# A change to a kernel

A Trainium2 kernel in raw Bass. Each change is traced through the code before it is run; then its result is given, and at the end why.

## The inputs

The reference program's inputs, by name, type and shape:

~~~text
L0_attn_x: float32 [2, 1024, 256]
L0_attn_Wq: float32 [256, 256]
L0_attn_bq: float32 [256]
L0_attn_Bq: float32 [16, 256]
L0_attn_Aq: float32 [256, 16]
L0_attn_Wk: float32 [256, 256]
L0_attn_bk: float32 [256]
L0_attn_Bk: float32 [16, 256]
L0_attn_Ak: float32 [256, 16]
L0_attn_Wv: float32 [256, 256]
L0_attn_bv: float32 [256]
L0_attn_Bv: float32 [16, 256]
L0_attn_Av: float32 [256, 16]
L0_attn_Wo: float32 [256, 256]
L0_attn_bo: float32 [256]
L0_attn_Bo: float32 [16, 256]
L0_attn_Ao: float32 [256, 16]
L0_ffn_W_q: float32 [256, 128]
L0_ffn_keys: float32 [2, 64, 64]
L0_ffn_down_embed: float32 [512, 256]
L0_ffn_up_embed: float32 [512, 256]
L0_ffn_gate_w: float32 [256, 1024]
L0_ffn_up_w: float32 [256, 1024]
L0_ffn_down_w: float32 [1024, 256]
~~~

## The kernel

This version passes the check below. Parts that the changes do not touch are left out, as marked.

~~~python
from contextlib import ExitStack
import concourse.bass as bass
from concourse import mybir
F32 = mybir.dt.float32
F32R = mybir.dt.float32r
ALU = mybir.AluOpType
ACT = mybir.ActivationFunctionType
AXIS_X = mybir.AxisListType.X
ds = bass.ds
P = 128
BATCH, SEQ, DIM = 2, 1024, 256
TOKENS = BATCH * SEQ
KT = DIM // P
TILES = TOKENS // P
JT = SEQ // P
CHUNK = 512
CHUNKS = TOKENS // CHUNK
CT = CHUNK // P
# ... lines 19 to 21 left out
INTER, EXPERTS, KEYS, RETRIEVAL, TOP = 1024, 512, 64, 128, 8
GRID_ROWS = EXPERTS // KEYS
FT = INTER // P
ET = EXPERTS // P
UNITS = FT + ET
EPS = 1e-5
HALF_INTER = INTER // 2
def product3(pe, out, w, x):
    last = len(w) - 1
    for k, ((w_hi, w_lo), (x_hi, x_lo)) in enumerate(zip(w, x)):
        pe.matmul(out, w_hi, x_hi, start=(k == 0), stop=False)
        pe.matmul(out, w_lo, x_hi, start=False, stop=False)
        done = pe.matmul(out, w_hi, x_lo, start=False, stop=(k == last))
    return done
# ... lines 36 to 43 stand in the diff
        self.mean = sb("norm_mean", [P, TILES], F32)
        self.var = sb("norm_var", [P, TILES], F32)
        self.rstd = sb("norm_rstd", [P, TILES], F32)
        self.xn = sb("norm_xn", [P, 2, PAIR_TILES, DIM], F32)
class Norm:
    def __init__(self, name, sem, space, halves):
        self.xhi, self.xlo = halves
        self.work, self.mean, self.var, self.rstd, self.xn = space.work, space.mean, space.var, space.rstd, space.xn
# ... lines 52 to 59 stand in the diff
        hi = self.xhi[:, :, :, :].rearrange("p k b s -> p k (b s)")
# ... lines 61 to 68 stand in the diff
    even_mean, odd_mean = some(stats[:, :, 1]), some(stats[:, :, 4])
    even_m2, odd_m2 = some(stats[:, :, 2]), some(stats[:, :, 5])
    work = [some(n.work[:, i, :]) for i in range(4)]
    done = batch * 7
    v.tensor_tensor(work[0], even_mean, odd_mean, ALU.add).then_inc(n.var_done, 1)
    v.tensor_tensor(work[1], even_mean, odd_mean, ALU.subtract).then_inc(n.var_done, 1)
    v.tensor_tensor(work[2], even_m2, odd_m2, ALU.add).then_inc(n.var_done, 1)
    v.wait_ge(n.var_done, done + 3)
    v.tensor_scalar(some(n.mean[:, :]), work[0], 0.5, None, ALU.mult).then_inc(n.var_done, 1)
    v.tensor_tensor(work[3], work[1], work[1], ALU.mult).then_inc(n.var_done, 1)
    v.wait_ge(n.var_done, done + 5)
    v.tensor_scalar(work[0], work[3], 0.25, EPS, ALU.mult, ALU.add).then_inc(n.var_done, 1)
    v.wait_ge(n.var_done, done + 6)
    v.scalar_tensor_tensor(out=some(n.var[:, :]), in0=work[2], scalar=1.0 / DIM, in1=work[0],
                           op0=ALU.mult, op1=ALU.add).then_inc(n.var_done, 1)
def deviations_on_gpsimd(pool, n, minus_half, some, batch):
    pool.wait_ge(n.var_done, (batch + 1) * 7)
    pool.tensor_tensor(some(n.rstd[:, :]), some(n.var[:, :]), some(minus_half), ALU.pow).then_inc(n.rstd_done, 1)
def normalize_on_vector(v, n, x_sb, q, tiles, batch):
    v.wait_ge(n.rstd_done, batch + 1)
    if q >= 2:
        v.wait_ge(n.turned, q - 1)
    for i, t in enumerate(tiles):
        v.tensor_scalar(n.xn[:, q % 2, i, :], x_sb[:, t, :], n.mean[:, t:t + 1], n.rstd[:, t:t + 1],
                        ALU.subtract, ALU.mult).then_inc(n.xn_done, 1)
def turn_on_tensor(pe, n, q, bank, ident):
    pe.wait_ge(n.xn_done, (q + 1) * PAIR_TILES)
# ... lines 96 to 100 left out
def by_halves(bank):
    return bank.rearrange("p (k i s) -> p k i s", k=KT, i=PAIR_TILES)
def by_features(bank):
    return bank.rearrange("p (k s) -> p k s", k=KT)
# ... lines 105 to 111 stand in the diff
        self.hi, self.lo = {"gate": wide[0], "up": wide[1]}, {"gate": wide[2], "up": wide[3]}
        self.late = [[block.rearrange("p (i x) -> p i x", i=JT // 2) for block in pair]
                     for pair in (blocks[4:6], blocks[6:8])]
        self.raw_in = {piece: sem(f"ffn_{piece}_in") for piece in self.PIECES}
        self.hi_done, self.lo_done = sem("ffn_weights_hi"), sem("ffn_weights_lo")
        self.lo_done_on_vector = sem("ffn_weights_lo_on_vector")
# ... lines 118 to 127 left out
    def views(self, piece):
# ... lines 129 to 131 left out
        w, half = piece[:-1], int(piece[-1])
        at = slice(half * HALF_INTER, (half + 1) * HALF_INTER)
        return self.hi[w][:, :, at], self.lo[w][:, :, at]
    def fetch(self, sp, dram, piece, raw):
        if not piece.startswith("late"):
            w, half = piece[:-1], int(piece[-1])
# ... lines 138 to 147 left out
    def load(self, sp, dram, piece):
        if piece.startswith("late") and int(piece[4:]) >= 2:
            sp.wait_ge(self.lo_done, self.order_on_gpsimd(f"late{int(piece[4:]) - 2}") + 1)
        self.fetch(sp, dram, piece, self.raw[piece]).then_inc(self.raw_in[piece], 16)
# ... lines 152 to 158 left out
    def load_again(self, sp, dram, i, places):
        if i >= 2:
            sp.wait_ge(self.again_lo, i - 1)
        self.fetch(sp, dram, self.AGAIN[i], self.raw_again(i, places)).then_inc(self.again_in[i % 2], 16)
    def round_again(self, act, i, places):
        act.wait_ge(self.again_in[i % 2], (i // 2 + 1) * 16)
        act.activation(self.views(self.AGAIN[i])[0], self.raw_again(i, places), ACT.Copy).then_inc(self.again_hi, 1)
    def subtract_again(self, pool, i, places):
        hi, lo = self.views(self.AGAIN[i])
        pool.wait_ge(self.again_hi, i + 1)
        pool.tensor_tensor(lo, self.raw_again(i, places), hi.bitcast(F32), ALU.subtract).then_inc(self.again_lo, 1)
    def round_on_scalar(self, act, piece):
        act.wait_ge(self.raw_in[piece], 16)
        act.activation(self.views(piece)[0], self.raw[piece], ACT.Copy).then_inc(self.hi_done, 1)
# ... lines 173 to 185 stand in the diff
    def __init__(self, nc, scope, sem, space):
        flat = space[:, :, :, :].rearrange("p a j d -> p (a j d)")
# ... lines 188 to 193 left out
        self.hi = {p: scope.enter_context(nc.sbuf_tensor(f"w{p}_hi", [P, KT, DIM], F32R)) for p in "qkv"}
        self.lo = {p: scope.enter_context(nc.sbuf_tensor(f"w{p}_lo", [P, KT, DIM], F32R)) for p in "qkv"}
        self.raw_in = sem("proj_weights_in")
        self.update_ready, self.whole_done = sem("proj_update_ready"), sem("proj_whole_done")
        self.hi_done, self.lo_done = sem("proj_w_hi_done"), sem("proj_w_lo_done")
    def load(self, sp, dram):
        for p in "qkv":
            sp.dma_start(self.whole[p], dram[f"w{p}_t"].rearrange("(k p) o -> p k o", p=P)
                         ).then_inc(self.raw_in, 16)
            sp.dma_start(self.lora_b[p], dram[f"lora_b{p}"]).then_inc(self.raw_in, 16)
            sp.dma_start(self.lora_a[p], dram[f"lora_a{p}_t"]).then_inc(self.raw_in, 16)
# ... lines 205 to 217 left out
    def round_on_scalar(self, act, i):
        p = "qkv"[i]
        act.wait_ge(self.whole_done, i + 1)
        act.activation(self.hi[p][:, :, :], self.whole[p], ACT.Copy).then_inc(self.hi_done, 1)
# ... lines 222 to 226 left out
    def split(self, p, at):
        return [(self.hi[p][:, k, at], self.lo[p][:, k, at]) for k in range(KT)]
class OutputProjection:
# ... lines 230 to 240 left out
    def load(self, sp, dram):
        sp.dma_start(self.w[:, :, :], dram["wo_t"].rearrange("(k p) o -> p k o", p=P)).then_inc(self.raw_in, 16)
        sp.dma_start(self.lora_b[:, :], dram["lora_bo"]).then_inc(self.raw_in, 16)
        sp.dma_start(self.lora_a[:, :], dram["lora_ao_t"]).then_inc(self.raw_in, 16)
# ... lines 245 to 249 left out
    def turn_on_tensor(self, pe, r, bank, attn_out, ident):
        for k in range(KT):
            for i in range(PAIR_TILES):
                b, j = divmod(2 * r + i, JT)
                at = (k * PAIR_TILES + i) * P
                turn = pe.transpose(bank[:, at:at + P], attn_out[:, k * BATCH + b, j, :], ident)
# ... lines 256 to 264 left out
class FfnSpace:
# ... lines 266 to 271 left out
            self.routes = sb("routes", [P, JT, 2, 2, KEYS])
            self.sums = sb("sums", [P, 2, 2, GRID_ROWS, KEYS])
            self.full = sb("full", [P, 2, KT, PAIR_TILES, P])
# ... lines 275 to 294 left out
        self.full_done, self.rows_done = sem_of(f"{name}_full_done"), sem_of(f"{name}_rows_done")
        self.rows_out = sem_of(f"{name}_rows_out")
    def routes_of(self, q):
        b, j = divmod(2 * q, JT)
        return self.routes[:, j:j + 2, b, :, :]
def routing_rows(pe, s, q, bank, weights_of):
    w = KEYS * 2
    for i in range(PAIR_TILES):
        for k in range(KT):
            rows = pe.matmul(bank[:, i * w:(i + 1) * w], s.full[:, q % 2, k, i, :], weights_of(i, k),
                             start=(k == 0), stop=(k == KT - 1))
    rows.then_inc(s.rows_done, 1)
class LastMix:
# ... lines 308 to 311 left out
    def turn_on_tensor(self, pe, bank, ident):
        pe.wait_ge(self.mixed_out, GROUPS)
        for qt in range(JT // 2):
            turn = pe.transpose(bank[:, qt * P:(qt + 1) * P], self.mixed[:, qt * P:(qt + 1) * P], ident)
# ... lines 316 to 332 left out
def ffn_block(block, sem_of, dram, keep, weights, layer, norm, space, raw=None, proj=None, project=None, last=None):
    first = layer == 0
    x_sb, ident = keep["x"], keep["ident"]
# ... lines 336 to 338 left out
    PIECES = weights.PIECES
    def sem(n):
        return sem_of(f"{name}_{n}")
    n, s = norm, space
    hi, lo = weights.hi, weights.lo
    routes, sums, full, out_rows, tanh, gated = s.routes, s.sums, s.full, s.out_rows, s.tanh, s.gated
# ... lines 345 to 347 left out
    gate_ps, up_ps, mix_ps, out_ps = s.gate_ps, s.up_ps, s.mix_ps, s.out_ps
    full_done, rows_done, rows_out = s.full_done, s.rows_done, s.rows_out
    if first:
# ... lines 351 to 357 stand in the diff
                  [out_rows[:, i, :] for i in range(2)])
    ones_set = sem("ones_set")
    scored, route_exp, scaled, grid_done = sem("scored"), sem("route_exp"), sem("scaled"), sem("grid_done")
    blended, clip_done, mix_turned = sem("blended"), sem("clip_done"), sem("mix_turned")
    gate_ready, up_ready = sem("gate_ready"), sem("up_ready")
    tanh_done, gated_done, hidden_done = sem("tanh_done"), sem("gated_done"), sem("hidden_done")
# ... lines 364 to 376 stand in the diff
    def pair_beside(u, later):
        return PAIR_AT.index(u - later) if not first and u - later in PAIR_AT else None
    def pair_bank(p, second):
        return (up_ps if p == 1 else mix_ps)[:, second, :]
    def pair_tiles(a, p):
        return a[:, JT + 2 * p:JT + 2 * p + 2]
# ... lines 383 to 402 stand in the diff
        c, place = divmod(u, UNITS)
        if first and c and 0 <= place - at < 2:
            return JT + 2 * (c - 1) + place - at
        return None
# ... lines 407 to 425 stand in the diff
            proj.load_biases(sp, dram)
        else:
            out_tiles = dram["out"].rearrange("(t p) d -> p t d", p=P)
            for c in range(CHUNKS):
                sp.wait_ge(x_updated, (c + 1) * CT)
                sp.dma_start(out_tiles[:, c * CT:(c + 1) * CT, :], x_sb[:, c * CT:(c + 1) * CT, :]
                             ).then_inc(stored, 16)
            sp.wait_ge(stored, CHUNKS * 16)
# ... lines 434 to 452 stand in the diff
                pe.wait_ge(last.group_out, 2 * GROUPS)
                pe.wait_ge(n.lo_done, JT // 2 - 1)
            elif p == 1:
                pe.wait_ge(hidden_done, PAIR_AT[1] - 1)
            else:
                pe.wait_ge(x_updated, (p - 1) * CT)
            project.turn_on_tensor(pe, JT // 2 + p, pair_bank(p, 0), last.attn_out, ident[:, :]
                                   ).then_inc(project.turned, 1)
        def output_product(p):
            pe.wait_ge(project.columns_done, p + 1)
            if p == 0:
                pe.wait_ge(n.lo_done, JT // 2)
            elif p == 1:
                pe.wait_ge(hidden_done, PAIR_AT[1])
# ... lines 467 to 483 left out
        def up_bank_free(u):
            c, m = divmod(u, UNITS)
            if u < 2:
                return
# ... lines 488 to 494 stand in the diff
                pe.wait_ge((n.lo_done, rows_out)[m], JT // 2 + 2)
            else:
                pe.wait_ge(hidden_done, u - 4)
        def mix_bank_free(u):
            c, e = u // UNITS, u % UNITS - FT
            if e == 0:
# ... lines 501 to 508 stand in the diff
                pe.wait_ge(x_updated, c * CT)
                if first and c == CHUNKS - 1:
                    pe.wait_ge(raw.whole_done, 3)
        def gate(u):
# ... lines 513 to 529 stand in the diff
            product3(pe, gate_ps[:, u % 2, :], gate_weight(m), n.tokens(c)).then_inc(gate_ready, 1)
        def up(u):
            c, m = divmod(u, UNITS)
            if first and c == 0 and m == 0:
                weights.wait_split(pe, "up0")
            elif first and c == 0 and m == FT // 2:
                weights.wait_split(pe, "up1")
            up_bank_free(u)
            product3(pe, up_ps[:, u % 2, :], up_weight(m), n.tokens(c)).then_inc(up_ready, 1)
# ... lines 539 to 545 left out
        def down(u):
            c, m = divmod(u, UNITS)
            piece = (m if m < FT else m - FT + 12) // 2
            if first and c == 0 and m % 2 == 0:
                weights.wait_split(pe, f"late{piece}")
# ... lines 551 to 558 stand in the diff
                at = slice(m % 2 * DIM + k * P, m % 2 * DIM + (k + 1) * P)
                w_hi, w_lo = weights.late_hi(piece)[:, at], weights.late_lo(piece)[:, at]
# ... lines 561 to 565 left out
        def turn_out(c):
            pe.wait_ge(out_copied, (c + 1) * KT)
            pe.wait_ge(hidden_done, (c + 1) * UNITS)
# ... lines 569 to 574 left out
        pe.wait_ge(keep["ident_done"], 2)
        if first:
            pe.wait_ge(wq_in, 16)
            pe.wait_ge(keys_in, 16)
            fold_ps = gate_ps[:, 0, :].rearrange("p (k t h y) -> p k t h y", k=KT, t=2, h=2)
            for half in range(2):
                for k in range(KT):
                    for t in range(2):
                        fold = pe.matmul(fold_ps[:, k, t, half, :], wq_rows[:, half, k * P:(k + 1) * P],
                                         keys_sb[:, t, :], start=True, stop=True)
# ... lines 585 to 594 stand in the diff
                pe.wait_ge(rows_out, JT // 2 - 1)
                last.turn_on_tensor(pe, out_ps[:, 0, :], ident[:, :])
            if pair_beside(u, 0) is not None:
# ... lines 598 to 613 stand in the diff
                    pe.wait_ge(x_updated, 3 * CT)
                if i == 2:
                    pe.wait_ge(raw.whole_done, 1)
                raw.update_on_tensor(pe, i, mix_ps[:, i % 2, :])
            if u >= DOWN_LAG:
# ... lines 619 to 624 stand in the diff
                pair_rows(pair_beside(u, 2))
        if first:
            for m in range(2):
                if m == 0:
                    pe.wait_ge(hidden_done, (CHUNKS - 1) * UNITS + FT)
                    pe.wait_ge(n.lo_done, JT + 2 * (CHUNKS - 1))
# ... lines 631 to 637 left out
        turn_out(CHUNKS - 1)
    @block.scalar
# ... lines 640 to 654 stand in the diff
            act.activation(s.routes_of(JT // 2 + p),
                           pair_bank(p, 1)[:, 0:4 * KEYS].rearrange("p (i h k) -> p i h k", i=PAIR_TILES, h=2),
                           ACT.Copy).then_inc(rows_out, 1)
# ... lines 658 to 670 left out
        def round_hidden(u):
            act.wait_ge(hidden_done, u + 1)
# ... lines 673 to 676 left out
        def copy_out(c):
            act.wait_ge(down_done, (c + 1) * UNITS)
            if c:
                act.wait_ge(out_turned, c)
# ... lines 681 to 696 stand in the diff
            gate_tanh(u)
            if u == 0 and not first:
                last.copy_on_scalar(act, out_ps[:, 0, :])
# ... lines 700 to 704 left out
            if pair_beside(u, 0) is not None:
# ... lines 706 to 720 stand in the diff
                copy_out(u // UNITS - 1)
# ... lines 722 to 730 left out
    def _(pool):
        def split(piece):
            weights.subtract(pool, piece)
# ... lines 734 to 750 left out
        if first:
            pool.memset(ident[:, :], 0.0).then_inc(ident_zero, 1)
            pool.memset(keep["minus_half"][:, :], -0.5).then_inc(keep["ident_done"], 1)
            pool.wait_ge(ident_zero, 1)
            pool.affine_select(out=ident[:, :], in_=ident[:, :], compare_op=ALU.not_equal, fill=1.0, base=0,
                               pattern=[[-1, P]], channel_multiplier=1).then_inc(keep["ident_done"], 1)
            pool.wait_ge(keep["ident_done"], 2)
# ... lines 758 to 776 stand in the diff
                elif i in (6, 7):
                    clip(c, i - 6)
            p = pair_beside(u, 0)
# ... lines 780 to 784 left out
    def _(v):
        stats = keep["stats"]
        def statistics(t):
# ... lines 788 to 803 stand in the diff
            v.wait_ge(project.out_ready, p + 1)
# ... lines 805 to 808 left out
            v.wait_ge(keep["stats_done"], 2 * TILES + t + 2)
# ... lines 810 to 812 left out
        def pair_sums(c, jp, h):
            v.tensor_tensor(sums[:, jp, h, :, :],
                            r(c, jp)[:, 0, h, 0:GRID_ROWS].unsqueeze(2).broadcast_to([P, GRID_ROWS, KEYS]),
                            r(c, jp)[:, 1, h, :].unsqueeze(1).broadcast_to([P, GRID_ROWS, KEYS]),
# ... lines 817 to 825 stand in the diff
                    v.max(best[:, jp, b, h, :], r(c, jp)[:, b, h, :]).then_inc(scored, 1)
# ... lines 827 to 831 left out
            v.tensor_tensor(expo[:, jp, :, :, :].rearrange("p b h k -> p (b h) k"),
                            r(c, jp).rearrange("p b h k -> p (b h) k"),
                            best[:, jp, :, :, 0:1].rearrange("p b h o -> p (b h) o").broadcast_to([P, 4, KEYS]),
                            ALU.subtract).then_inc(scored, 1)
# ... lines 836 to 874 left out
        def unit(u):
# ... lines 876 to 891 left out
            v.tensor_tensor(hidden[:, u % HIDDEN_RING, :].rearrange("p (j i h) -> p j i h", j=2, h=2),
                            gated[:, :].rearrange("p (j i h) -> p j i h", j=2, h=2),
                            mix_ps[:, e % 2, :].rearrange("p (j h i) -> p j i h", j=2, h=2),
                            ALU.mult).then_inc(hidden_done, 1)
        def update(c):
            v.wait_ge(out_turned, c + 1)
            for tt in range(CT):
                v.scalar_tensor_tensor(out=x_sb[:, c * CT + tt, :],
                                       in0=mix_ps[:, tt // 2, tt % 2 * DIM:(tt % 2 + 1) * DIM], scalar=0.25,
                                       in1=x_sb[:, c * CT + tt, :], op0=ALU.mult, op1=ALU.add
                                       ).then_inc(x_updated, 1)
            if first:
# ... lines 904 to 935 stand in the diff
        for u in range(UNITS_ALL):
# ... lines 937 to 944 stand in the diff
                normalize(XN_AT[u])
# ... lines 946 to 952 stand in the diff
                normalize(JT // 2 + pair_beside(u, 1))
            if pair_beside(u, 2) is not None:
                low_parts(JT // 2 + pair_beside(u, 2))
# ... lines 956 to 968 left out
SLOTS = 4
# ... lines 970 to 975 left out
LAST = CHUNKS - 1
# ... lines 977 to 984 left out
class Projections:
    def __init__(self, sb, sem, raw, norm, blocks, v_rows):
        self.raw, self.norm, self.v_rows = raw, norm, v_rows
        by_features = [block.rearrange("p (k s) -> p k s", k=KT) for block in blocks]
# ... lines 989 to 992 left out
        self.ready, self.hi_done, self.lo_done = sem("proj_ready"), sem("proj_hi_done"), sem("proj_lo_done")
        self.rows_done, self.rows_out = sem("proj_rows_done"), sem("proj_rows_out")
# ... lines 995 to 1011 left out
    def round_on_scalar(self, act, m, bank):
        p, f, _ = self.what(m)
        if m == 0:
            act.wait_ge(self.bias_in, 32)
        act.wait_ge(self.ready, m + 1)
        act.activation(self.halves(m)[0], bank, ACT.Identity, bias=self.bias[p][:, f:f + 1]).then_inc(self.hi_done, 1)
# ... lines 1018 to 1041 left out
class Stacks:
# ... lines 1043 to 1045 left out
    def load_part(self, queue, proj, g, p, i):
        stack, hi, lo = {"q": self.q, "k": self.k}[p], proj.hi[p][batch_of(g)], proj.lo[p][batch_of(g)]
        part = {"q": (hi, hi, lo), "k": (hi, lo, hi)}[p][i]
# ... lines 1049 to 1052 left out
    def load(self, queue, proj, g, only="qk"):
        for p in only:
            for i in range(3):
                self.load_part(queue, proj, g, p, i)
def attention_block(nc, block, sem, dram, keep, attn, proj, norm, halves, weights, project, later, later_space):
# ... lines 1058 to 1094 left out
    with ExitStack() as scope:
# ... lines 1096 to 1143 left out
        mix_ps, out_ps = later_space.mix_ps, later_space.out_ps
        full, full_done = later_space.full, later_space.full_done
        rows_done, rows_out = later_space.rows_done, later_space.rows_out
# ... lines 1147 to 1151 left out
        def _(sp):
# ... lines 1153 to 1173 left out
            sp.wait_ge(proj.rows_done, TILES)
# ... lines 1175 to 1178 left out
            for g in range(GROUPS - 1):
# ... lines 1180 to 1182 left out
                if g + SLOTS < GROUPS:
                    sp.wait_ge(ring_in, element(g, SCORES - 1) + 1)
# ... lines 1185 to 1191 stand in the diff
                pool.memset(values[s][:, :, :, :], 0.0).then_inc(v_set, 1)
                pool.wait_ge(v_set, 2 * s + 1)
# ... lines 1194 to 1196 left out
            def load_values(g):
# ... lines 1198 to 1202 left out
                pool.wait_ge(proj.rows_out, (batch_of(g) + 1) * JT // 2)
# ... lines 1204 to 1257 left out
        def _(pe):
            ident = attn["ident"]
            def max_pair(g, m, j):
                qt, half, s = m // 2, m % 2, g % SLOTS
# ... lines 1262 to 1282 left out
            def turn_out(g):
                out = ring_slot(out_turn_element(g))
                pe.wait_ge(mixed_out, g + 1)
                for qt in range(KEY_TILES // 2):
                    turn = pe.transpose(out[:, qt * P:(qt + 1) * P], mixed[:, qt * P:(qt + 1) * P], ident)
                turn.then_inc(ring_in, 1)
            def score(g, i):
                kt, half, j, s = i // 4, i // 2 % 2, i % 2, g % SLOTS
# ... lines 1291 to 1358 left out
                turn_on_tensor(pe, norm, JT + 2 * LAST + q, front_bank("turn", q), ident)
# ... lines 1360 to 1408 left out
        def _(act):
# ... lines 1410 to 1416 left out
            def exponential(g, i):
                kt, half, j = i // 4, i // 2 % 2, i % 2
# ... lines 1419 to 1440 left out
            def high_parts(q):
                act.wait_ge(norm.turned, JT + 2 * LAST + q + 1)
                act.activation(norm.along(norm.xhi, LAST * CT + 2 * q), by_features(front_bank("turn", q)), ACT.Copy
                               ).then_inc(norm.hi_done, 1)
# ... lines 1445 to 1492 left out
        def _(v):
# ... lines 1494 to 1504 left out
                                maxima[:, g % 2, :, 1, :], ALU.max).then_inc(group_max, 1)
            def low_part(m):
# ... lines 1507 to 1515 stand in the diff
            last_rows(1)
            for m in range(6, 10):
                low_part(m)
            for q in range(2):
                t = LAST * CT + 2 * q
                v.wait_ge(norm.hi_done, JT + 2 * LAST + q + 1)
                v.tensor_tensor(norm.along(norm.xlo, t), by_features(front_bank("turn", q)),
                                norm.along(norm.xhi, t).bitcast(F32), ALU.subtract).then_inc(norm.lo_done, 1)
# ... lines 1524 to 1558 left out
def macaron(nc, dram):
    with ExitStack() as outer:
        def sb(name, shape, dt):
            return outer.enter_context(nc.sbuf_tensor(name, shape, dt))
        def sem(name):
            return outer.enter_context(nc.semaphore(name))
        keep = {
            "x": sb("x_sb", [P, TILES, DIM], F32),
            "ident": sb("ident", [P, P], F32),
            "minus_half": sb("minus_half", [P, TILES], F32),
            "route_w": sb("route_w", [P, KT, 2, 2, KEYS], F32),
            "stats": sb("stats", [P, TILES, 6], F32),
            "stats_done": sem("stats_done"),
# ... lines 1572 to 1577 left out
        weights = FfnWeights(sem, blocks)
        halves = [sb(f"ffn_x{i}", [P, KT, BATCH, SEQ], F32R) for i in ("hi", "lo")]
        space = NormSpace(sb)
        norm, later = Norm("norm0", sem, space, halves), Norm("norm1", sem, space, halves)
# ... lines 1582 to 1590 left out
        ffn_block(block, sem, dram, keep, weights, 1, later, later_space, project=project, last=last)
def kernel(L0_attn_x, L0_attn_Wq, L0_attn_bq, L0_attn_Bq, L0_attn_Aq, L0_attn_Wk, L0_attn_bk, L0_attn_Bk,
# ... lines 1593 to 1612 left out
    arrays, dram = {}, {}
    for name, a in laid.items():
        arrays[f"in_{name}"] = a = np.ascontiguousarray(a)
        dram[name] = nc.dram_tensor(f"in_{name}", a.shape, mybir.dt.from_np(a.dtype), kind="ExternalInput").ap()
    dram["out"] = nc.dram_tensor("out", (TOKENS, DIM), F32, kind="ExternalOutput").ap()
# ... lines 1618 to 1620 left out
~~~

## The check

Each version is built for the chip and then run in the instruction-level simulator with its race detector on. The run must end, and the outputs must be finite and agree with the reference within bounds. A version can fail by a data race, a semaphore race, a deadlock, NaN or inf, wrong values, a read of memory that it has not written, or a refusal by the build. The simulator fills memory that was never written with NaN and refuses most reads of bytes that still belong to an earlier tile.

## Change 1, to the kernel above

~~~diff
--- before.py
+++ after.py
@@ -36,8 +36,9 @@
 UNITS_ALL = CHUNKS * UNITS
 HIDDEN_RING, SPLIT_RING = 3, 3
 ROUTE_PAIRS = 2 * CHUNKS
-EARLY_PAIRS = JT // 2
 PAIR_TILES = 2
+STEP_TILE = (0, 2, 8, 4, 6, 10, 12, 14)
+CHUNK_ORDER = (0, 2, 1, 3)
 class NormSpace:
     def __init__(self, sb):
         self.work = sb("norm_work", [P, 4, TILES], F32)
@@ -52,8 +53,6 @@
         self.var_done, self.rstd_done = sem(f"{name}_var_done"), sem(f"{name}_rstd_done")
         self.xn_done, self.turned = sem(f"{name}_xn_done"), sem(f"{name}_turned")
         self.hi_done, self.lo_done = sem(f"{name}_hi_done"), sem(f"{name}_lo_done")
-    def across(self, part, j):
-        return part[:, :, :, j * P:(j + 1) * P]
     def along(self, part, t):
         return part[:, :, :, :].rearrange("p k b s -> p k (b s)")[:, :, t * P:(t + 2) * P]
     def tokens(self, c):
@@ -61,8 +60,6 @@
         lo = self.xlo[:, :, :, :].rearrange("p k b s -> p k (b s)")
         at = slice(c * CHUNK, (c + 1) * CHUNK)
         return [(hi[:, k, at], lo[:, k, at]) for k in range(KT)]
-def tiles_across(a, half):
-    return a.rearrange("p (b j) -> p b j", b=BATCH)[:, :, half * EARLY_PAIRS:(half + 1) * EARLY_PAIRS]
 def tiles_along(a, c):
     return a[:, c * CT:(c + 1) * CT]
 def variances_on_vector(v, n, stats, some, batch):
@@ -105,7 +102,7 @@
 class FfnWeights:
     PARTS = ("gate", "up")
     PIECES = ("gate0", "up0", "late0", "gate1", "up1") + tuple(f"late{i}" for i in range(1, JT))
-    ON_VECTOR = "up0"
+    ON_VECTOR = ("gate0", "up0")
     AGAIN = ("gate0", "gate1", "up0", "up1") + tuple(f"late{i}" for i in range(JT))
     def __init__(self, sem, blocks):
         wide = [block.rearrange("p (k f) -> p k f", k=KT) for block in blocks[0:4]]
@@ -173,13 +170,13 @@
     def subtract(self, engine, piece):
         hi, lo = self.views(piece)
         engine.wait_ge(self.hi_done, self.PIECES.index(piece) + 1)
-        done = self.lo_done_on_vector if piece == self.ON_VECTOR else self.lo_done
+        done = self.lo_done_on_vector if piece in self.ON_VECTOR else self.lo_done
         engine.tensor_tensor(lo, self.raw[piece], hi.bitcast(F32), ALU.subtract).then_inc(done, 1)
     def order_on_gpsimd(self, piece):
-        return [p for p in self.PIECES if p != self.ON_VECTOR].index(piece)
+        return [p for p in self.PIECES if p not in self.ON_VECTOR].index(piece)
     def wait_split(self, pe, piece):
-        if piece == self.ON_VECTOR:
-            pe.wait_ge(self.lo_done_on_vector, 1)
+        if piece in self.ON_VECTOR:
+            pe.wait_ge(self.lo_done_on_vector, self.ON_VECTOR.index(piece) + 1)
         else:
             pe.wait_ge(self.lo_done, self.order_on_gpsimd(piece) + 1)
 class RawProjections:
@@ -351,7 +348,8 @@
         wq_rows = hidden[0:RETRIEVAL // 2, 0, :].rearrange("p (h x) -> p h x", h=2)
         keys_sb = hidden[0:RETRIEVAL // 2, 1, 0:2 * KEYS].rearrange("p (t k) -> p t k", t=2)
         wq_in, keys_in = sem("wq_in"), sem("keys_in")
-        x_in = [sem(f"x_in{i}") for i in range(CHUNKS)]
+        X_PARTS = ((0, 2), (2, 4), (8, 12), (4, 8), (12, 16))
+        x_in = [sem(f"x_in{i}") for i in range(len(X_PARTS))]
         ident_zero, folded, fold_out = sem("ident_zero"), sem("folded"), sem("fold_out")
     weights.stand([sums[:, i, :, :, :].rearrange("p h a b -> p (h a b)") for i in range(2)],
                   [mix[:, i, :, :].rearrange("p h e -> p (h e)") for i in range(2)],
@@ -364,13 +362,10 @@
     hidden_hi_done, hidden_lo_done = sem("hidden_hi_done"), sem("hidden_lo_done")
     down_done = sem("down_done")
     out_copied, out_turned, x_updated, stored = sem("out_copied"), sem("out_turned"), sem("x_updated"), sem("stored")
-    def tiles_of(j):
-        return j, JT + j
-    if first:
-        ROUTE_AT = [[max(c * UNITS - 4, 0) + i for i in range(8)] for c in range(CHUNKS)]
-    else:
-        ROUTE_AT = [[3, 4, 4, 5, 5, 6, 6, 7], [12, 13, 14, 15, 16, 17, 18, 18]]
-        ROUTE_AT += [[c * UNITS - 4 + i for i in range(8)] for c in (2, 3)]
+    ROUTE_AT = [[3, 4, 4, 5, 5, 6, 6, 7], [12, 13, 14, 15, 16, 17, 18, 18]]
+    ROUTE_AT += [[c * UNITS - 4 + i for i in range(8)] for c in (2, 3)]
+    ROUTE_ROWS = (3, 6, 7, 8) if first else tuple(JT // 2 + c + 1 for c in range(CHUNKS))
+    TOKEN_STEPS = (2, 5, 6, 8) if first else tuple(2 * (c + 1) for c in range(CHUNKS))
     def routing_beside(u):
         return [(c, i) for c in range(CHUNKS) for i, at in enumerate(ROUTE_AT[c]) if at == u]
     PAIR_AT = (1, 8, 15, 27)
@@ -383,20 +378,25 @@
     def turn_bank(q):
         if not first:
             return pair_bank(q - JT // 2, 0)
-        return mix_ps[:, q % 2, :] if q < 6 else up_ps[:, q % 2, :]
+        if q >= JT:
+            return up_ps[:, q % 2, :]
+        return up_ps[:, 0, :] if q == 5 else mix_ps[:, q if q < 2 else 0, :]
+    def tile_of(q):
+        if not first:
+            return 2 * q
+        return STEP_TILE[q] if q < JT else 2 * (q - JT)
     def part_of(part, q):
-        return n.across(part, q) if first and q < JT else n.along(part, 2 * (q - JT) if first else 2 * q)
-    def turned_of(q):
-        return by_halves(turn_bank(q)) if first and q < JT else by_features(turn_bank(q))
-    def rows_bank(j):
-        return out_ps[:, j % 2, :] if j < EARLY_PAIRS else turn_bank(j)
-    TURN_AT = {0: 4, 1: 5, 8: 6, 9: 7} if first else {}
-    ROWS_AT = {3: 4, 4: 5, 10: 6, 11: 7} if first else {}
-    HI_AT = {0: 4, 1: 5, 8: 6, 9: 7} if first else {}
-    ROUTES_AT = {4: 4, 5: 5, 11: 6, 12: 7} if first else {}
-    LO_AT = {0: 4, 1: 5, 9: 6, 10: 7} if first else {}
-    XN_AT = {2: 6, 3: 7} if first else {}
-    SPLIT_AT = {0: 4, 1: 5, 2: 6, 3: 7, 4: 8, 5: 9, 6: 10, 7: 11}
+        return n.along(part, tile_of(q))
+    def rows_bank(q):
+        if q < 2:
+            return out_ps[:, q, :]
+        return up_ps[:, 1, :] if q == 5 else mix_ps[:, 1, :]
+    TURN_AT = {2: 2, 4: 3, 6: 4, 8: 5, 15: 6, 17: 7} if first else {}
+    ROWS_AT = {0: 0, 1: 1, 2: 2, 4: 3, 6: 4, 9: 5, 16: 6, 18: 7} if first else {}
+    ROUTES_AT = {1: 0, 2: 1, 3: 2, 5: 3, 7: 4, 10: 5, 17: 6, 19: 7} if first else {}
+    XN_AT = {0: 2, 3: 3, 5: 4, 7: 5, 11: 6, 13: 7} if first else {}
+    NORM_AT, NORM_POOL_AT = ({1: 2, 9: 3}, {0: 2, 9: 3}) if first else ({}, {})
+    SPLIT_AT = {u: u + 3 for u in range(9)}
     POST_TURN, POST_HI, POST_LO, POST_VAR, POST_RSTD, POST_XN = 8, 8, 9, 3, 4, 6
     LORA_AT = 3 * UNITS + 5
     def post_step(u, at):
@@ -407,19 +407,20 @@
     @block.sync
     def _(sp):
         if first:
-            sp.dma_start(wq_rows, dram["retrieval_t"].rearrange("(h d) x -> d h x", h=2)
-                         ).then_inc(wq_in, 16)
-            sp.dma_start(keys_sb, dram["keys"].rearrange("t d k -> d t k")).then_inc(keys_in, 16)
             x_tiles = dram["x"].rearrange("(t p) d -> p t d", p=P)
-            def load_x(c):
-                sp.dma_start(x_sb[:, c * CT:(c + 1) * CT, :], x_tiles[:, c * CT:(c + 1) * CT, :]
-                             ).then_inc(x_in[c], 16)
+            def load_x(i):
+                a, b = X_PARTS[i]
+                sp.dma_start(x_sb[:, a:b, :], x_tiles[:, a:b, :]).then_inc(x_in[i], 16)
             load_x(0)
+            load_x(1)
+            weights.load(sp, dram, "gate0")
+            weights.load(sp, dram, "up0")
             load_x(2)
-            for piece in PIECES[:6]:
+            weights.load(sp, dram, "late0")
+            load_x(3)
+            for piece in PIECES[3:6]:
                 weights.load(sp, dram, piece)
-            load_x(1)
-            load_x(3)
+            load_x(4)
             raw.load(sp, dram)
             for piece in PIECES[6:]:
                 weights.load(sp, dram, piece)
@@ -434,19 +435,28 @@
     @block.tensor
     def _(pe):
         def turn(q):
-            if 2 <= q < 6:
-                pe.wait_ge(n.lo_done, q - 1)
-            elif q >= 6:
+            if 2 <= q < 5:
+                pe.wait_ge(n.lo_done, q if q > 2 else 1)
+            elif q == 6:
+                pe.wait_ge(x_updated, CT)
+            elif q == 7:
+                pe.wait_ge(n.lo_done, 7)
+            elif q >= 5:
                 u = next(u for u in range(UNITS_ALL) if TURN_AT.get(u) == q or post_step(u, POST_TURN) == q)
                 pe.wait_ge(hidden_done, u - 1)
             turn_on_tensor(pe, n, q, turn_bank(q), ident[:, :])
-        def rows_product(j):
-            pe.wait_ge(full_done, j + 1)
-            if 2 <= j < EARLY_PAIRS:
-                pe.wait_ge(rows_out, j - 1)
-            if j >= EARLY_PAIRS:
-                pe.wait_ge(n.lo_done, j + 1)
-            routing_rows(pe, s, j, rows_bank(j), lambda i, k: keep["route_w"][:, k, i, :, :]
+        def rows_product(q):
+            pe.wait_ge(full_done, q + 1)
+            if q == 2:
+                pe.wait_ge(n.lo_done, 2)
+            elif q in (3, 4, 7):
+                pe.wait_ge(rows_out, q)
+            elif q == 5:
+                pe.wait_ge(hidden_done, FT)
+            elif q == 6:
+                pe.wait_ge(x_updated, CT)
+            b = tile_of(q) // JT
+            routing_rows(pe, s, q, rows_bank(q), lambda i, k: keep["route_w"][:, k, b, :, :]
                          .rearrange("p h k -> p (h k)"))
         def turn_attention(p):
             if p == 0:
@@ -488,7 +498,7 @@
             if m >= 2:
                 pe.wait_ge(hidden_done, u - 1)
             elif first and c == 1:
-                pe.wait_ge(rows_out, JT - 1 + m)
+                pe.wait_ge((n.lo_done, rows_out)[m], 6)
             elif first:
                 pe.wait_ge(n.lo_done, JT + 2 * (c - 2) + m + 1)
             elif c == 1:
@@ -501,8 +511,8 @@
                 pe.wait_ge(clip_done, 2 * (c + 1))
             if e >= 2:
                 pe.wait_ge(hidden_done, u - 1)
-            elif first and c == 0:
-                pe.wait_ge(rows_out, EARLY_PAIRS + 1 + e)
+            elif first and c < 2:
+                pe.wait_ge((n.lo_done, rows_out)[e], (5, 8)[c])
             elif not first and c < CHUNKS - 1:
                 pe.wait_ge((n.lo_done, rows_out)[e], JT // 2 + (1, 3, 4)[c])
             else:
@@ -513,17 +523,16 @@
             c, m = divmod(u, UNITS)
             if u >= 2:
                 pe.wait_ge(gated_done, u - 1)
+            if first and m == 0:
+                pe.wait_ge(n.lo_done, TOKEN_STEPS[c])
             if first and c == 0 and m == 0:
-                pe.wait_ge(n.lo_done, EARLY_PAIRS)
                 weights.wait_split(pe, "gate0")
             elif first and c == 0 and m == FT // 2:
                 weights.wait_split(pe, "gate1")
             elif first and c == 0 and m == FT:
                 weights.wait_split(pe, "late5")
-            elif first and c == 1 and m == 0:
-                pe.wait_ge(n.lo_done, JT)
             elif not first and m == 0:
-                pe.wait_ge(n.lo_done, 2 * (c + 1))
+                pe.wait_ge(n.lo_done, TOKEN_STEPS[c])
                 weights.wait_again(pe, "up1")
             elif not first and c == 0 and m == FT:
                 weights.wait_again(pe, "late5")
@@ -551,8 +560,10 @@
             if not first and c == 0 and m % 2 == 0:
                 weights.wait_again(pe, f"late{piece}")
             if u == 0:
-                pe.wait_ge(rows_out, EARLY_PAIRS)
-                if not first:
+                if first:
+                    pe.wait_ge(rows_out, 2)
+                else:
+                    pe.wait_ge(rows_out, JT // 2)
                     pe.wait_ge(last.copied, 1)
             pe.wait_ge(hidden_lo_done, u + 1)
             for k in range(KT):
@@ -585,10 +596,7 @@
             fold.then_inc(folded, 1)
             pe.wait_ge(fold_out, 1)
             turn(0)
-            for j in range(1, EARLY_PAIRS):
-                turn(j)
-                rows_product(j - 1)
-            rows_product(EARLY_PAIRS - 1)
+            turn(1)
         for u in range(UNITS_ALL):
             gate(u)
             if u == 0 and not first:
@@ -598,16 +606,14 @@
                 turn_attention(pair_beside(u, 0))
             if pair_beside(u, 2) is not None:
                 turn_pair(pair_beside(u, 2))
+            if u in TURN_AT:
+                turn(TURN_AT[u])
             if u % UNITS < FT:
                 up(u)
             else:
                 turn_mix(u)
-            if u in TURN_AT:
-                turn(TURN_AT[u])
             if post_step(u, POST_TURN) is not None:
                 turn(post_step(u, POST_TURN))
-            if u in ROWS_AT:
-                rows_product(ROWS_AT[u])
             if first and LORA_AT <= u < LORA_AT + 3:
                 i = u - LORA_AT
                 if i == 0:
@@ -619,6 +625,8 @@
                 if u % UNITS == DOWN_LAG and u > UNITS:
                     turn_out(u // UNITS - 1)
                 down(u - DOWN_LAG)
+            if u in ROWS_AT:
+                rows_product(ROWS_AT[u])
             if pair_beside(u, 0) is not None:
                 output_product(pair_beside(u, 0))
             if pair_beside(u, 2) is not None:
@@ -640,15 +648,15 @@
     def _(act):
         def high_parts(q):
             act.wait_ge(n.turned, q + 1)
-            if q < JT:
-                if q >= 2:
-                    act.wait_ge(rows_done, q - 1)
-                act.activation(full[:, q % 2, :, :, :], by_halves(turn_bank(q)), ACT.Copy).then_inc(full_done, 1)
-            act.activation(part_of(n.xhi, q), turned_of(q), ACT.Copy).then_inc(n.hi_done, 1)
-        def routes_out(j):
-            act.wait_ge(rows_done, j + 1)
-            act.activation(routes[:, j, :, :, :],
-                           rows_bank(j)[:, 0:4 * KEYS].rearrange("p (b h k) -> p b h k", b=2, h=2),
+            act.activation(part_of(n.xhi, q), by_features(turn_bank(q)), ACT.Copy).then_inc(n.hi_done, 1)
+        def whole_parts(q):
+            if q >= 2:
+                act.wait_ge(rows_done, q - 1)
+            act.activation(full[:, q % 2, :, :, :], by_halves(turn_bank(q)), ACT.Copy).then_inc(full_done, 1)
+        def routes_out(q):
+            act.wait_ge(rows_done, q + 1)
+            act.activation(s.routes_of(tile_of(q) // 2),
+                           rows_bank(q)[:, 0:4 * KEYS].rearrange("p (i h k) -> p i h k", i=PAIR_TILES, h=2),
                            ACT.Copy).then_inc(rows_out, 1)
         def pair_routes_out(p):
             act.wait_ge(rows_done, JT // 2 + p + 1)
@@ -681,16 +689,18 @@
             for k in range(KT):
                 act.activation(out_rows[:, k, :], out_ps[:, k, :], ACT.Copy).then_inc(out_copied, 1)
         if first:
+            act.dma_start(wq_rows, dram["retrieval_t"].rearrange("(h d) x -> d h x", h=2)).then_inc(wq_in, 16)
+            act.dma_start(keys_sb, dram["keys"].rearrange("t d k -> d t k")).then_inc(keys_in, 16)
             act.wait_ge(folded, 1)
             act.activation(keep["route_w"][:, :, :, :, :].rearrange("p k t h y -> p (k t h y)"), gate_ps[:, 0, :],
                            ACT.Copy).then_inc(fold_out, 1)
+            weights.round_on_scalar(act, "gate0")
+            weights.round_on_scalar(act, "up0")
             high_parts(0)
-            weights.round_on_scalar(act, PIECES[0])
-            for j in range(1, EARLY_PAIRS):
-                high_parts(j)
-                weights.round_on_scalar(act, PIECES[j])
-                routes_out(j - 1)
-            routes_out(EARLY_PAIRS - 1)
+            high_parts(1)
+            whole_parts(0)
+            whole_parts(1)
+            weights.round_on_scalar(act, "late0")
         for u in range(UNITS_ALL):
             if u == 1 and not first:
                 act.wait_ge(weights.again_lo, len(weights.AGAIN))
@@ -706,15 +716,17 @@
                 attention_columns(pair_beside(u, 0))
             if pair_beside(u, 2) is not None:
                 high_parts(JT // 2 + pair_beside(u, 2))
+                whole_parts(JT // 2 + pair_beside(u, 2))
                 pair_routes_out(pair_beside(u, 2))
+            if u in ROUTES_AT:
+                routes_out(ROUTES_AT[u])
+            if u in TURN_AT:
+                high_parts(TURN_AT[u])
+                whole_parts(TURN_AT[u])
             if first and u in SPLIT_AT:
                 weights.round_on_scalar(act, PIECES[SPLIT_AT[u]])
-            if u in HI_AT:
-                high_parts(HI_AT[u])
             if post_step(u, POST_HI) is not None:
                 high_parts(post_step(u, POST_HI))
-            if u in ROUTES_AT:
-                routes_out(ROUTES_AT[u])
             if first and LORA_AT + 1 <= u < LORA_AT + 4:
                 raw.round_on_scalar(act, u - LORA_AT - 1)
             if u % UNITS == 1 and u > UNITS:
@@ -758,19 +770,21 @@
         pool.memset(ones[:, :], 1.0).then_inc(ones_set, 1)
         power = keep["minus_half"][:, :]
         if first:
-            deviations_on_gpsimd(pool, n, power, lambda a: tiles_across(a, 0), 0)
-            split("gate0")
+            deviations_on_gpsimd(pool, n, power, lambda a: tiles_along(a, CHUNK_ORDER[0]), 0)
             split("late0")
-            deviations_on_gpsimd(pool, n, power, lambda a: tiles_across(a, 1), 1)
+            deviations_on_gpsimd(pool, n, power, lambda a: tiles_along(a, CHUNK_ORDER[1]), 1)
             split("gate1")
         for u in range(UNITS_ALL):
+            if u in NORM_POOL_AT:
+                i = NORM_POOL_AT[u]
+                deviations_on_gpsimd(pool, n, power, lambda a, i=i: tiles_along(a, CHUNK_ORDER[i]), i)
             if first and u == 1:
                 split("up1")
             if first and 2 <= u < 9:
                 split(f"late{u - 1}")
             if first and u >= UNITS and u % UNITS == POST_RSTD:
                 c = u // UNITS - 1
-                deviations_on_gpsimd(pool, n, power, lambda a, c=c: tiles_along(a, c), 2 + c)
+                deviations_on_gpsimd(pool, n, power, lambda a, c=c: tiles_along(a, c), CHUNKS + c)
             for c, i in routing_beside(u):
                 if i in (4, 5):
                     expert_grid(c, i - 4)
@@ -788,16 +802,15 @@
             v.bn_stats(stats[:, t, :], x_sb[:, t, :]).then_inc(keep["stats_done"], 1)
         def low_parts(q):
             v.wait_ge(n.hi_done, q + 1)
-            v.tensor_tensor(part_of(n.xlo, q), turned_of(q), part_of(n.xhi, q).bitcast(F32), ALU.subtract
-                            ).then_inc(n.lo_done, 1)
+            v.tensor_tensor(part_of(n.xlo, q), by_features(turn_bank(q)), part_of(n.xhi, q).bitcast(F32),
+                            ALU.subtract).then_inc(n.lo_done, 1)
         def normalize(q):
+            t = tile_of(q)
             if not first:
-                normalize_on_vector(v, n, x_sb, q, (2 * q, 2 * q + 1), q - JT // 2 + 1)
-            elif q < JT:
-                normalize_on_vector(v, n, x_sb, q, tiles_of(q), q // EARLY_PAIRS)
+                batch = q - JT // 2 + 1
             else:
-                t = 2 * (q - JT)
-                normalize_on_vector(v, n, x_sb, q, (t, t + 1), 2 + t // CT)
+                batch = CHUNK_ORDER.index(t // CT) if q < JT else CHUNKS + t // CT
+            normalize_on_vector(v, n, x_sb, q, (t, t + 1), batch)
         def add_pair(p):
             t = JT + 2 * p
             pair = x_sb[:, t:t + 2, :].rearrange("p i d -> p (i d)")
@@ -817,9 +830,7 @@
                             ALU.add).then_inc(scored, 1)
         def score_keys(c, jp):
             j = 2 * c + jp
-            v.wait_ge(rows_out, j + 1 if first else JT // 2 + c + 1)
-            if first and j == 0:
-                v.wait_ge(weights.lo_done, weights.order_on_gpsimd("gate0") + 1)
+            v.wait_ge(rows_out, ROUTE_ROWS[c])
             pair_sums(c, jp, 0)
             for b in range(2):
                 for h in range(2):
@@ -904,32 +915,25 @@
                 for tt in range(CT):
                     v.wait_ge(x_updated, c * CT + tt + 1)
                     statistics(c * CT + tt)
+        def look(i):
+            v.wait_ge(x_in[i], 16)
+            for t in range(*X_PARTS[i]):
+                statistics(t)
+        def numbers(i):
+            v.wait_ge(keep["stats_done"], (i + 1) * CT)
+            variances_on_vector(v, n, stats, lambda a: tiles_along(a, CHUNK_ORDER[i]), i)
         if first:
-            def look(c):
-                v.wait_ge(x_in[c], 16)
-                for t in range(c * CT, (c + 1) * CT):
-                    statistics(t)
             look(0)
-            look(2)
-            counted = TILES // 2
-            v.wait_ge(keep["stats_done"], counted)
-            variances_on_vector(v, n, stats, lambda a: tiles_across(a, 0), 0)
+            look(1)
+            numbers(0)
+            weights.subtract(v, "gate0")
             normalize(0)
             normalize(1)
-            for j in range(EARLY_PAIRS):
-                if j == 2:
-                    look(1)
-                if j == 3:
-                    look(3)
-                if j == 1:
-                    weights.subtract(v, "up0")
-                low_parts(j)
-                if j + 2 < EARLY_PAIRS:
-                    normalize(j + 2)
-            v.wait_ge(keep["stats_done"], counted + TILES // 2)
-            variances_on_vector(v, n, stats, lambda a: tiles_across(a, 1), 1)
-            normalize(EARLY_PAIRS)
-            normalize(EARLY_PAIRS + 1)
+            weights.subtract(v, "up0")
+            low_parts(0)
+            low_parts(1)
+            look(2)
+            numbers(1)
         else:
             last.write_on_vector(v)
             v.wait_ge(keep["x_biased"], CHUNKS)
@@ -937,8 +941,11 @@
             unit(u)
             if u:
                 low_part(u - 1)
-            if u in LO_AT:
-                low_parts(LO_AT[u])
+            if u in TURN_AT:
+                low_parts(TURN_AT[u])
+            if u in NORM_AT:
+                look(NORM_AT[u] + 1)
+                numbers(NORM_AT[u])
             if post_step(u, POST_LO) is not None:
                 low_parts(post_step(u, POST_LO))
             if u in XN_AT:
@@ -946,7 +953,7 @@
             if first and u >= UNITS and u % UNITS == POST_VAR:
                 c = u // UNITS - 1
                 v.wait_ge(keep["stats_done"], TILES + (c + 1) * CT)
-                variances_on_vector(v, n, stats, lambda a, c=c: tiles_along(a, c), 2 + c)
+                variances_on_vector(v, n, stats, lambda a, c=c: tiles_along(a, c), CHUNKS + c)
             if post_step(u, POST_XN) is not None:
                 normalize(post_step(u, POST_XN))
             if pair_beside(u, 1) is not None:
@@ -1185,7 +1192,7 @@
                     stacks[g % SLOTS].load(sp, proj, g + SLOTS)
         @block.gpsimd
         def _(pool):
-            deviations_on_gpsimd(pool, norm, keep["minus_half"][:, :], lambda a: tiles_along(a, LAST), 2 + LAST)
+            deviations_on_gpsimd(pool, norm, keep["minus_half"][:, :], lambda a: tiles_along(a, LAST), CHUNKS + LAST)
             pool.memset(one_rows[:, :], 1.0).then_inc(ones_set, 1)
             pool.memset(minus_one[:, :], -1.0).then_inc(ones_set, 1)
             for s in range(SLOTS):
@@ -1507,9 +1514,9 @@
                 proj.low_on_vector(v, m, front_bank("product", m))
             def last_rows(q):
                 t = LAST * CT + 2 * q
-                normalize_on_vector(v, norm, keep["x"], JT + 2 * LAST + q, (t, t + 1), 2 + LAST)
+                normalize_on_vector(v, norm, keep["x"], JT + 2 * LAST + q, (t, t + 1), CHUNKS + LAST)
             v.wait_ge(keep["stats_done"], 2 * TILES)
-            variances_on_vector(v, norm, keep["stats"], lambda a: tiles_along(a, LAST), 2 + LAST)
+            variances_on_vector(v, norm, keep["stats"], lambda a: tiles_along(a, LAST), CHUNKS + LAST)
             low_part(4)
             low_part(5)
             last_rows(0)
~~~

### Trace

1. Hunks in diff order.
- Constants: `EARLY_PAIRS` goes; `STEP_TILE` and `CHUNK_ORDER` come.
- `across` and `tiles_across` go.
- `ON_VECTOR` becomes gate0 and up0; `subtract`, `order_on_gpsimd` and `wait_split` follow it.
- `X_PARTS` gives five x loads and five semaphores.
- The `ROUTE_AT`, `ROUTE_ROWS`, `TOKEN_STEPS`, bank and schedule tables are new.
- Sync: new load order; wq and keys move to the scalar queue.
- Tensor: new waits in `turn`, `rows_product`, `up_bank_free`, `mix_bank_free`, `gate`, `down`; loop places move.
- Scalar: `high_parts` splits into itself and `whole_parts`; `routes_out` writes `routes_of`.
- GpSimd: four deviation batches.
- Vector: `look` and `numbers`; the gate0 wait in `score_keys` goes. Later batches become `CHUNKS + c`, also in attention.

2. Indices. Steps q=0..7 hold tile pairs starting at 0,2,8,4,6,10,12,14.
- Chunk 0 needs q0,q1; chunk 1 needs q3,q4; chunk 2 needs q2,q5; chunk 3 needs q6,q7. In-order `lo_done` counts are 2,5,6,8, which equals `TOKEN_STEPS`.
- Routing c=0 reads columns 0,1 of both batches, q0 and q2: 3 rows. c=1 needs q1,q5: 6. c=2 needs q3,q6: 7. c=3 needs q4,q7: 8. `ROUTE_ROWS` agrees.
- `routes_of(tile_of(q) // 2)` for q2 gives divmod(8,8), so b=1 and j=0: right. The old weight index i was the batch; the new `b = tile_of(q) // JT` is the same thing.

3. Statistics. `numbers(i)` waits for 4(i+1).
- Looks 0,1 give tiles 0-3; look 2 gives 8-11; look 3 (u=1) gives 4-7; look 4 (u=9) gives 12-15. These match chunks 0,2,1,3.
- `var_done` bases are 0,7,14,21, then 28 for batch 4 at u=15; the last batch is 7. GpSimd runs batches 0,1,2,3 in the same order, then 4+c. `normalize(3)` uses `CHUNK_ORDER.index(1)`=2 and waits `rstd_done` 3. Closed.

4. Do weight splits block? Scalar rounds gate0, up0, late0, then `u + 3`: gate1 at u=0 through late7 at u=8. GpSimd order is late0, gate1, up1, late1..7, as `order_on_gpsimd` says. Vector gives 1 for gate0 and 2 for up0, matching `wait_split`. GpSimd's batch 2 waits for Vector at u=1, which needs only gate0 and up0. Gate1 and up1 are due at u=4. No cycle.

5. Does the removed gate0 wait expose `sums`? The old wait guarded raw data in `sums` that GpSimd subtracted. The placement lines are left out, but the printed wait identifies the reader.

6. `xn` ring. `normalize(2)` waits turned 1; 3 waits 2; 4 (u=5) waits 3, turned at u=2; 5 (u=7) waits 4; 6 (u=11) waits 5; 7 (u=13) waits 6, turned at u=8; 8 (u=18) waits 7; 9 (u=19) waits 8. All turns come earlier.

7. Bank reuse. `low_parts` waits only for `hi_done`; `whole_parts(q)` reads the same bank after `high_parts(q)`. Can `lo_done` free a bank while Scalar still reads it?
- turn(2) into mix 0 waits `lo_done` 1, but rows 0 at u=0 already made the tensor queue wait `full_done` 1.
- turn(3): rows 2 waited `full_done` 3. turn(4): rows 3 waited 4. turn_mix at u=8: rows 4 waited 5. up(12): rows 5 waited 6. turn(7): rows 6 waited 7. turn_mix at u=20: rows 7 waited 8.
- rows 2 into mix 1: rows 1 waited `full_done` 2, and `lo_done` 2 covers Vector.
Every overwrite is covered.

8. Other banks. turn(5) at u=8 uses up 0 after `hidden_done` 7, so units 0 to 6 are done. rows 5 uses up 1 after 8. up(13) waits `rows_out` 6. rows 3, 4 and 7 wait 3, 4 and 7. down(0) waits `rows_out` 2 before writing `out_ps`; rows 1 was issued at u=1 and its copy stands in Scalar's u=2.

9. turn(6) at u=15 waits `x_updated` 4. Does `turn_out(0)` come earlier? `DOWN_LAG` is left out. Layer 1 has `turn_attention` for p=2 at u=15, also before `up`, with `pe.wait_ge(x_updated, (p - 1) * CT)`, the same 4 at the same place. So turn_out(0), at u = 12 + lag, precedes u=15 and the lag is at most 2; Vector's update likewise needs nothing later. A lag of 1 is excluded too: `low_part(u - 1)` follows `unit(u)`, so down(u) needs unit u+1, while `up(u + 1)` precedes down(u) even then; that alone does not fix it.

10. Correction to step 9: a lag of 1 is not excluded by that argument, since up(1) precedes down(0) at u=1. With lag 1, down(0) would precede rows 1 and wait for it. But Scalar's `copy_out` stands at u=13, which suits down(11) issued there, a lag of 2. The constant remains unseen; 2 is the reading that fits.

11. Scalar and Vector on one bank. After `high_parts(q)` bumps `hi_done`, Vector's `low_parts(q)` reads the bank while Scalar's `whole_parts(q)` may still read it. The old order copied `full` first, so Vector came after both. For q=2 in mix 0 nothing orders these two reads. The Trainium skill's PSUM page says two engines on one bank and quadrant collide on the chip, reads against reads included. By content nothing changes and no write takes part; the check's data race names a bank conflict, without saying whether two reads count. This stays open.

12. Legality. Scalar may issue the wq and keys loads: the Trainium skill's DMA page puts plain loads on SP or ACT. They are awaited through `wq_in` and `keys_in`. The 256-column views fit a 512-float bank, and the GpSimd pow operands stay in SBUF. Layer 1 passes q=4..7, so `tile_of` gives 2q, as before.

13. Weighing. Counts, tile maps, rings and write-after-read orders close. The riskiest new access is `whole_parts` reading a turned bank after `high_parts`; against overwriting it is closed by `pe.wait_ge(full_done, q + 1)` ahead of each reuse. Its unordered read beside Vector's is the remaining doubt, a bank conflict if the detector counts reads. With no unordered write found, the forecast is a pass, with B the next most likely.

Verdict before the run: it passes the check (chance of passing: 60 in 100).

### Result

The version failed with a data race.

~~~text
PsumBankConflict: PSUM bank conflict (core 0): Activation READ(ffn0_mix_ps) and the earlier DVE READ(ffn0_mix_ps) both use PSUM bank 4, partitions 0-31, and nothing orders them: the earlier instruction is DVE instruction #18 and engine Activation is only synchronized with DVE instructions through #16.
Prior Instruction I-1870 : DVE TensorTensor wait:S[norm0_hi_done]>=1 out=[dt.float32r@ffn_xlo_set:[[4096, 128], [2048, 2], [1, 256]]] in=[dt.float32@ffn0_mix_ps_set:[[1024, 128], [1, 512]], dt.float32@ffn_xhi_set:[[4096, 128], [2048, 2], [1, 256]]] op=AluOpType.subtract  update:S[norm0_lo_done]++1
Current Instruction I-1317 : ACT Activation out=[dt.float32@ffn0_full_set:[[1024, 128], [1, 512]]] in=[dt.float32@ffn0_mix_ps_set:[[1024, 128], [1, 512]], 0, 1, 0] func=ActivationFunctionType.Copy  update:S[ffn0_full_done]++1
~~~

## Trying a fix

Step 11 found this: Activation I-1317 is `whole_parts` writing `ffn0_full`, DVE I-1870 is `low_parts` released by `norm0_hi_done` >= 1, both reading bank 4. Copying `full` before the `hi_done` increment, at all three call sites, orders them without a new semaphore.

~~~diff
--- before.py
+++ after.py
@@ -651,4 +651,5 @@
             act.activation(part_of(n.xhi, q), by_features(turn_bank(q)), ACT.Copy).then_inc(n.hi_done, 1)
         def whole_parts(q):
+            act.wait_ge(n.turned, q + 1)
             if q >= 2:
                 act.wait_ge(rows_done, q - 1)
@@ -697,8 +698,8 @@
             weights.round_on_scalar(act, "gate0")
             weights.round_on_scalar(act, "up0")
+            whole_parts(0)
             high_parts(0)
+            whole_parts(1)
             high_parts(1)
-            whole_parts(0)
-            whole_parts(1)
             weights.round_on_scalar(act, "late0")
         for u in range(UNITS_ALL):
@@ -716,12 +717,12 @@
                 attention_columns(pair_beside(u, 0))
             if pair_beside(u, 2) is not None:
+                whole_parts(JT // 2 + pair_beside(u, 2))
                 high_parts(JT // 2 + pair_beside(u, 2))
-                whole_parts(JT // 2 + pair_beside(u, 2))
                 pair_routes_out(pair_beside(u, 2))
             if u in ROUTES_AT:
                 routes_out(ROUTES_AT[u])
             if u in TURN_AT:
+                whole_parts(TURN_AT[u])
                 high_parts(TURN_AT[u])
-                whole_parts(TURN_AT[u])
             if first and u in SPLIT_AT:
                 weights.round_on_scalar(act, PIECES[SPLIT_AT[u]])
~~~

`low_parts(q)` now follows both Scalar reads, as before the change, and every `lo_done` wait also covers `full`. `high_parts(q)` now stands behind `rows_done` q - 1, but `rows_product(q - 2)` is issued before `turn(q)` at every step, so no cycle arises. No count moves. The remaining risk is a later fault that the early stop hid, such as the `x_updated` wait at u=15, which rests on the unseen `DOWN_LAG`. Chance of passing: 82 in 100.

The patched version passed the check.

The run confirms the repaired build and its order in the simulator's check; the patched version was not run on a chip. The patch cures the fault by restoring the old order. It gives up the overlap of Vector's low part with Scalar's `full` copy, and `high_parts` now follows the `rows_done` wait where q is 2 or more. A wait for `full_done` at q + 1 in `low_parts` is another place (not run), but only for q below `JT`: the later steps make no `full` copy, so such a wait would never end there. No run tested the layer 1 hunk alone.

## Why change 1 failed

The rule is in the message and in the Trainium skill's PSUM page: a ScalarE read with a VectorE read on one bank and quadrant is a collision, giving an error and mostly wrong data. Before the change, `full` was copied ahead of the `xhi` activation that increments `hi_done`, so Vector came after both Scalar reads. A chip would be harmed whenever the two overlap (not run).

The trace in hindsight. Step 11 found the mechanism but took q=2 as its case; q=0 comes first. It then wrote "By content nothing changes and no write takes part", right after citing a page that counts reads against reads and says colliding readers mostly get wrong data. It left open "whether two reads count", though the cited page settles that for the chip. Its words "the check's data race names a bank conflict" are not borne out by the check as printed, which lists a data race and names no bank conflict.

Step 13 let that doubt lose to "no unordered write found", a test the rule does not use. Step 7 asked only about overwriting, so its covered banks say nothing about this pair. The removed lines of `high_parts` showed what had ordered the reads. The fault was certain from missing waits, not merely possible. Step 9's exclusion of a lag of 1 was already corrected in step 10.

To carry over. When a change moves one engine's read of a PSUM bank to after the increment that releases another engine's read of that bank, look for a wait between the two reads. On one bank and quadrant, a Scalar read against a Vector read counts as a conflict.
